# A change to a kernel

A Trainium2 kernel in Tile. Each change is traced through the code before it is run; then its result is given, and at the end why.

## The inputs

From the reference program:

~~~python
kernel_name = 'mk_adj_resnorm_d2_adj_512_2eb7de'
def setup_inputs(seed: int = 0):
    np.random.seed(seed)
    _w = jnp.asarray
    def _rec_inputs():
        import jax
        import jax.numpy as jnp
        _gk = jax.random.key(seed)
        x = -0.000929 + 1 * jax.random.normal(jax.random.fold_in(_gk, 1), (32, 512, 512), jnp.float32)
        _a = jax.random.bernoulli(jax.random.fold_in(_gk, 2), 0.03125, (512, 512))
        adj = _a.astype(jnp.int32)
        return x, adj
    x, adj = _rec_inputs()
    def _L0_gnn_setup():
        import jax, jax.numpy as jnp
        import numpy as np
        B, K, DIN, DOUT = (32, 64, 512, 512)
        key = jax.random.key(seed)
        k1, k2, k3, k4 = jax.random.split(key, 4)
        x = jax.random.normal(k1, (B, K, DIN), dtype=jnp.float32)
        adj = jax.random.randint(k2, (K, K), 0, 2, dtype=jnp.int32)
        W = jax.random.normal(k3, (DOUT, 2 * DIN), dtype=jnp.float32) * 0.02
        b = jax.random.normal(k4, (DOUT,), dtype=jnp.float32) * 0.02
        return {'x': x, 'adj': adj, 'W': W, 'b': b}
    _L0_gnn_all = _L0_gnn_setup()
    _L0_gnn_in = {k: v for k, v in _L0_gnn_all.items() if k in ('W', 'b', )}
    del _L0_gnn_all
    def _L1_gnn_setup():
        import jax, jax.numpy as jnp
        import numpy as np
        D_MODEL = 512
        NUM_HEADS = 8
        D_HEAD = D_MODEL // NUM_HEADS
        B, N = (4, 2048)
        key = jax.random.key(seed)
        ks = jax.random.split(key, 10)
        s = 1.0 / np.sqrt(D_MODEL)
        inp = {'h': jax.random.normal(ks[0], (B, N, D_MODEL), dtype=jnp.float32), 'adj': jax.random.randint(ks[1], (N, N), 0, 2, dtype=jnp.int32), 'Wq': jax.random.uniform(ks[2], (D_MODEL, D_MODEL), jnp.float32, -s, s), 'bq': jax.random.uniform(ks[3], (D_MODEL,), jnp.float32, -s, s), 'Wk': jax.random.uniform(ks[4], (D_MODEL, D_MODEL), jnp.float32, -s, s), 'bk': jax.random.uniform(ks[5], (D_MODEL,), jnp.float32, -s, s), 'Wv': jax.random.uniform(ks[6], (D_MODEL, D_MODEL), jnp.float32, -s, s), 'bv': jax.random.uniform(ks[7], (D_MODEL,), jnp.float32, -s, s), 'Wo': jax.random.uniform(ks[8], (D_MODEL, D_MODEL), jnp.float32, -s, s), 'bo': jax.random.uniform(ks[9], (D_MODEL,), jnp.float32, -s, s)}
        return inp
    _L1_gnn_all = _L1_gnn_setup()
    _L1_gnn_in = {k: v for k, v in _L1_gnn_all.items() if k in ('Wq', 'bq', 'Wk', 'bk', 'Wv', 'bv', 'Wo', 'bo', )}
    del _L1_gnn_all
    return {
        "x": x,
        "adj": adj,
        "L0_gnn_W": _L0_gnn_in["W"],
        "L0_gnn_b": _L0_gnn_in["b"],
        "L1_gnn_Wq": _L1_gnn_in["Wq"],
        "L1_gnn_bq": _L1_gnn_in["bq"],
        "L1_gnn_Wk": _L1_gnn_in["Wk"],
        "L1_gnn_bk": _L1_gnn_in["bk"],
        "L1_gnn_Wv": _L1_gnn_in["Wv"],
        "L1_gnn_bv": _L1_gnn_in["bv"],
        "L1_gnn_Wo": _L1_gnn_in["Wo"],
        "L1_gnn_bo": _L1_gnn_in["bo"],
    }
~~~

## The kernel

This version passes the check below.

~~~python
from contextlib import ExitStack
from types import SimpleNamespace
import concourse.bass as bass
import concourse.tile as tile
from concourse import mybir
from concourse.masks import make_identity
from concourse._compat import with_exitstack
FT = mybir.dt.float32
FR = mybir.dt.float32r
BF = mybir.dt.bfloat16
I32 = mybir.dt.int32
AF = mybir.ActivationFunctionType
OP = mybir.AluOpType
AX = mybir.AxisListType
P = 128
H = 8
EPS = 1e-5
BIG = 1e30
SAFE = 1e18
@with_exitstack
def gnn_attention_kernel(
    ctx: ExitStack,
    tc: tile.TileContext,
    x: bass.AP,
    adj: bass.AP,
    wiT: bass.AP,
    wjT: bass.AP,
    b0: bass.AP,
    wqT: bass.AP,
    bq: bass.AP,
    wkT: bass.AP,
    bk: bass.AP,
    wvT: bass.AP,
    bv: bass.AP,
    woT: bass.AP,
    bo: bass.AP,
    out: bass.AP,
):
    nc = tc.nc
    B, N, D = x.shape
    NC = N // P
    DC = D // P
    HP = H // 2
    HD = D // H
    Q = N // 2
    QSCALE = HD ** -0.5
    assert N == 512 and D == 512 and HD == 64
    const = ctx.enter_context(tc.tile_pool(name="const", bufs=1))
    psum = ctx.enter_context(tc.tile_pool(name="psum", bufs=2, space=bass.MemoryType.PSUM))
    dram = ctx.enter_context(tc.tile_pool(name="dram", bufs=1, space=bass.MemoryType.DRAM))
    ctx.enter_context(tc.manual_schedule())
    fast = ctx.enter_context(ExitStack())
    pools = SimpleNamespace(work=fast.enter_context(tc.tile_pool(name="work", bufs=2)))
    def work(shape, name, bufs, dtype=FT):
        return pools.work.tile(shape, dtype, name=name, bufs=bufs)
    def big():
        return work([P, 4, N], "big", 6)
    def mm_tile(bank):
        return psum.tile([P, 512], FT, name="mm" + bank, bufs=1)
    def ov_tile():
        return psum.tile([P, 512], FT, name="ov", bufs=2)
    def sc_tile():
        return psum.tile([P, 2, N], FT, name="sc", bufs=2)
    def turn_tile():
        return sc_tile()[:, 0, :]
    XT, XD, AX_T, HT, MV = {}, {}, {}, {}, {}
    QT, KT, V, OT = {}, {}, {}, {}
    TX, TA, TH, TO = {}, {}, {}, {}
    def rows(ap):
        return ap.rearrange("(c p) d -> p c d", p=P)
    def load_x(b):
        XT[b] = work([P, NC, D], "xh", 3)
        nc.sync.dma_start(XT[b], rows(x[b]))
    def load_row(name, src):
        t = const.tile([P, D], FT, name=name)
        nc.gpsimd.dma_start(t, bass.AP(tensor=src.tensor, offset=src.offset, ap=[[0, P], [1, D]]))
        return t
    def load_col(name, src):
        t = const.tile([P, DC], FT, name=name)
        nc.gpsimd.dma_start(t, src)
        return t
    def load_w(t, src, eng):
        eng.dma_start(t, rows(src))
        return t
    adj_i = work([P, NC, N], "big", 6, I32)
    nc.sync.dma_start(adj_i, rows(adj))
    wo = work([P, NC, D], "xh", 3)
    load_x(0)
    W = {}
    W["wj"] = load_w(big(), wjT, nc.scalar)
    W["wi"] = load_w(big(), wiT, nc.scalar)
    W["wv"] = load_w(work([P, NC, D], "v", 2), wvT, nc.sync)
    W["wq"] = load_w(work([P, NC, D], "v", 2), wqT, nc.scalar)
    ident = const.tile([P, P], FT, name="ident")
    make_identity(nc, ident)
    ones = const.tile([P, P], FT, name="ones")
    nc.gpsimd.memset(ones, 1.0)
    mhalf = const.tile([P, 1], FT, name="mhalf")
    nc.gpsimd.memset(mhalf, -0.5)
    b0_r = load_row("b0_r", b0)
    bo_r = load_row("bo_r", bo)
    bq_c = load_col("bq_c", bq)
    bk_c = load_col("bk_c", bk)
    bv_c = const.tile([P, DC], FT, name="bv_c")
    nc.gpsimd.dma_start(bv_c, bv.rearrange("(c p) -> p c", p=P))
    nc.gpsimd.tensor_scalar(bq_c, bq_c, QSCALE, 1.0, op0=OP.mult, op1=OP.mult)
    adj_f = big()
    nc.vector.tensor_copy(adj_f, adj_i)
    def turned(adj_f, t):
        for jc in range(NC):
            pt = turn_tile()
            for ic in range(NC):
                nc.tensor.transpose(pt[:, ic * P:(ic + 1) * P], adj_f[:, ic, jc * P:(jc + 1) * P], ident)
            nc.scalar.copy(t[:, jc, :], pt)
        return t
    adjT = turned(adj_f, big())
    W["wk"] = load_w(big(), wkT, nc.sync)
    W["wo"] = load_w(wo, woT, nc.sync)
    load_x(1)
    deg_c = const.tile([P, NC], FT, name="deg_c")
    nc.vector.reduce_sum(deg_c, adj_f, axis=AX.X)
    deg_r = const.tile([P, N], FT, name="deg_r")
    pd = mm_tile("a")
    for jc in range(NC):
        nc.tensor.matmul(pd, ones, adjT[:, jc, :], start=(jc == 0), stop=(jc == NC - 1))
    nc.scalar.copy(deg_r, pd)
    told = const.tile([P, B * HP + 1], FT, name="told")
    adjR = const.tile([P, NC, N], FR, name="adjR")
    nc.scalar.copy(adjR, adjT)
    SPLIT = {}
    def split(b, dc):
        xs = XT[b][:, :, dc * P:(dc + 1) * P]
        hi = work([P, NC, P], "xhi", 2, FR)
        lo = work([P, NC, P], "xlo", 2, FR)
        nc.scalar.copy(hi, xs)
        nc.gpsimd.tensor_sub(lo, xs, hi.bitcast(FT))
        SPLIT[b, dc] = (hi, lo)
    def ahead(b):
        split(b, 0)
        split(b, 1)
    ahead(0)
    RING = 12
    WS = {}
    def ring_tile():
        return work([P, 2, Q], "ring", RING)
    def combine(name, eng):
        w = W[name]
        if name == "wq":
            nc.scalar.mul(w, w, QSCALE)
        a11, a12, a21, a22 = [w[:, 2 * j:2 * j + 2, Q * i:Q * i + Q] for i in range(2) for j in range(2)]
        s1, s2, s3, s4, n22 = [ring_tile() for _ in range(5)]
        eng.tensor_tensor(s1, a21, a22, op=OP.add)
        eng.tensor_tensor(s2, s1, a11, op=OP.subtract)
        eng.tensor_tensor(s4, a12, s2, op=OP.subtract)
        eng.tensor_tensor(s3, a11, a21, op=OP.subtract)
        nc.scalar.mul(n22, a22, -1.0)
        for i, t in ((1, a11), (2, a12), (6, s2), (7, s3), (4, n22), (5, s1), (3, s4)):
            WS[name, i] = dram.tile([P, 2, Q], FT, name=f"{name}_{i}")
            nc.sync.dma_start(WS[name, i], t)
    KEYS, TILES = [], []
    ring = SimpleNamespace(used=0)
    def prefetch():
        while len(TILES) < min(len(KEYS), ring.used + RING):
            t = ring_tile()
            nc.sync.dma_start(t, WS[KEYS[len(TILES)]])
            TILES.append(t)
    def take(key):
        t = TILES[ring.used]
        assert KEYS[ring.used] == key
        ring.used += 1
        return t
    def ln_stats(mv, y):
        st = work([P, 6], "st", 4)
        nc.vector.bn_stats(st, y)
        nc.vector.bn_aggr(mv[:, 0:2], st)
        nc.gpsimd.tensor_scalar(mv[:, 2:3], mv[:, 1:2], EPS, 1.0, op0=OP.add, op1=OP.mult)
        nc.gpsimd.tensor_tensor(mv[:, 3:4], mv[:, 2:3], mhalf, OP.pow)
        nc.gpsimd.tensor_scalar(mv[:, 4:5], mv[:, 0:1], mv[:, 3:4], -1.0, op0=OP.mult, op1=OP.mult)
    def ln_apply(mv, y):
        nc.scalar.activation(y, y, AF.Identity, bias=mv[:, 4:5], scale=mv[:, 3:4])
    def stats(b, half):
        for ic in range(2 * half, 2 * half + 2):
            MV[b, ic] = work([P, 5], "mv", 12)
            ln_stats(MV[b, ic], XT[b][:, ic, :])
    def apply(b, half):
        for ic in range(2 * half, 2 * half + 2):
            ln_apply(MV.pop((b, ic)), XT[b][:, ic, :])
    def l0_gather(b, dc, adjT=None):
        xt = XT[b]
        if dc == 0:
            XD[b] = big()
            AX_T[b] = big()
        pt = turn_tile()
        for jc in range(NC):
            nc.tensor.transpose(pt[:, jc * P:(jc + 1) * P], xt[:, jc, dc * P:(dc + 1) * P], ident)
        nc.vector.tensor_mul(XD[b][:, dc, :], pt, deg_r)
        pm = mm_tile("b")
        if adjT is None:
            parts = SPLIT.pop((b, dc))
            for w in range(2):
                for jc in range(NC):
                    nc.tensor.matmul(pm, parts[w][:, jc, :], adjR[:, jc, :],
                                     start=(w == 0 and jc == 0), stop=(w == 1 and jc == NC - 1))
        else:
            for jc in range(NC):
                nc.tensor.matmul(pm, xt[:, jc, dc * P:(dc + 1) * P], adjT[:, jc, :],
                                 start=(jc == 0), stop=(jc == NC - 1))
        nc.scalar.copy(AX_T[b][:, dc, :], pm)
        if adjT is None and dc + 2 < DC:
            split(b, dc + 2)
    def base(b, half):
        for ic in range(2 * half, 2 * half + 2):
            y = XT[b][:, ic, :]
            nc.vector.scalar_tensor_tensor(y, b0_r, deg_c[:, ic:ic + 1], y, op0=OP.mult, op1=OP.add)
    def l0_norm(b, ic):
        y = XT[b][:, ic, :]
        if ic == 0:
            HT[b] = big()
        pt = turn_tile()
        for dc in range(DC):
            nc.tensor.transpose(pt[:, dc * P:(dc + 1) * P], y[:, dc * P:(dc + 1) * P], ident)
        nc.scalar.copy(HT[b][:, :, ic * P:(ic + 1) * P], pt.rearrange("p (c i) -> p c i", c=DC))
    def add_bo(b, half):
        for ic in range(2 * half, 2 * half + 2):
            y = XT[b][:, ic, :]
            nc.gpsimd.tensor_add(y, y, bo_r)
    def quarter(src, j, n):
        return src[:, 2 * j:2 * j + 2, Q * n:Q * n + Q]
    def ot_quarter(b):
        return lambda j, n: OT[b, j][:, :, Q * n:Q * n + Q]
    def combos(T, b, quarters, which, part=None):
        if b not in T:
            T[b] = big().rearrange("p t (c i) -> p t c i", c=2)
        c = slice(0, Q) if part is None else slice(part * P, part * P + P)
        t1, t2, t3, t4 = [T[b][:, i, :, c] for i in range(4)]
        b11, b12, b21, b22 = [quarters(j, n)[:, :, c] for j in range(2) for n in range(2)]
        for i in which:
            dst, p, q = {1: (t1, b12, b11), 2: (t2, b22, t1), 3: (t3, b22, b12), 4: (t4, t2, b21)}[i]
            nc.gpsimd.tensor_tensor(dst, p, q, op=OP.subtract)
    GROUP = {1: "X", 2: "X", 6: "Y", 7: "Y", 4: "Y", 5: "Z", 3: "Z"}
    OPEN = {}
    NAMES = {"l0": ("wi", "wj"), "pj": ("wo",), "v": ("wv",), "q": ("wq",), "k": ("wk",)}
    def sources(kind, b):
        if kind == "l0":
            return [(lambda j, n: quarter(XD[b], j, n), TX[b] if b in TX else None),
                    (lambda j, n: quarter(AX_T[b], j, n), TA[b] if b in TA else None)]
        if kind == "pj":
            return [(ot_quarter(b), TO[b] if b in TO else None)]
        return [(lambda j, n: quarter(HT[b], j, n), TH[b] if b in TH else None)]
    def piece(kind, b, i, bank):
        g = GROUP[i]
        first = (kind, b, g) not in OPEN
        if first:
            OPEN[kind, b, g] = mm_tile(bank)
        pm = OPEN[kind, b, g]
        terms = []
        for name, (quarters, T) in zip(NAMES[kind], sources(kind, b)):
            a = {1: (0, 0), 2: (1, 0), 3: (1, 1)}.get(i)
            terms.append((take((name, i)), quarters(*a) if a else T[:, {5: 0, 6: 1, 7: 2, 4: 3}[i]]))
        for c in range(2):
            for n, (w, t) in enumerate(terms):
                for kc in range(2):
                    cut = slice(c * P, (c + 1) * P)
                    lhs, rhs = (w[:, kc, cut], t[:, kc, :]) if kind in "qk" else (t[:, kc, cut], w[:, kc, :])
                    nc.tensor.matmul(pm[:, c * Q:(c + 1) * Q], lhs, rhs, start=first,
                                     stop=(kc == 1 and n == len(terms) - 1), skip_group_check=True)
                    first = False
        prefetch()
        pm = pm.rearrange("p (c i) -> p c i", c=2)
        if i == 1:
            p1 = OPEN[kind, b, "p1"] = work([P, 2, Q], "p1", 3)
            nc.scalar.copy(p1, pm)
        p1 = OPEN[kind, b, "p1"]
        f, n = {1: (0, 0), 2: (0, 0), 6: (0, 1), 3: (0, 1), 4: (1, 0), 7: (1, 1), 5: (1, 1)}[i]
        if kind in ("l0", "pj"):
            y = XT[b]
            if i == 1:
                for n, f in ((1, 0), (1, 1), (0, 1)):
                    d = quarter(y, n, f)
                    nc.gpsimd.tensor_tensor(d, d, p1, op=OP.add)
            else:
                d = quarter(y, n, f)
                nc.vector.tensor_tensor(d, d, pm, op=OP.add)
        elif kind == "v":
            if i == 1:
                V[b] = work([P, NC, D], "v", 2)
            d = quarter(V[b], n, f)
            if i == 2:
                nc.scalar.copy(d, pm)
            elif i in (6, 7, 4):
                nc.vector.tensor_tensor(d, pm, p1, op=OP.add)
            elif i != 1:
                nc.vector.tensor_tensor(d, d, pm, op=OP.add)
        else:
            T, bias = (QT, bq_c) if kind == "q" else (KT, bk_c)
            if i != 1 and (b, f) not in T:
                T[b, f] = work([P, 2, N], kind, 3)
            if i in (6, 7):
                nc.vector.tensor_tensor(T[b, f][:, :, Q * n:Q * n + Q], pm, p1, op=OP.add)
            elif i != 1:
                for c in range(2):
                    d = T[b, f][:, c, Q * n:Q * n + Q]
                    bc = bias[:, 2 * f + c:2 * f + c + 1]
                    if i == 2:
                        nc.scalar.activation(d, pm[:, c, :], AF.Identity, bias=bc, scale=1.0)
                    else:
                        o = p1[:, c, :] if i == 4 else d
                        nc.vector.scalar_tensor_tensor(d, pm[:, c, :], bc, o, op0=OP.add, op1=OP.add)
    E, ES, PV, RL = {}, {}, {}, {}
    def scores(b, hp, kc):
        ps = sc_tile()
        for s in range(2):
            r = slice(s * HD, (s + 1) * HD)
            nc.tensor.matmul(ps[:, s, :], KT[b, hp // 2][r, hp % 2, kc * P:(kc + 1) * P],
                             QT[b, hp // 2][r, hp % 2, :], start=True, stop=True)
        e = E[kc] = work([P, 2, N], "e", 4)
        nc.scalar.activation(ps, ps, AF.Exp)
        nc.vector.tensor_tensor(e, ps, edge[:, kc:kc + 1, :].to_broadcast([P, 2, N]), op=OP.mult)
    def presum(hp, half):
        if half == 0:
            ES[hp] = work([P, 2, N], "es", 1)
            nc.gpsimd.tensor_add(ES[hp], E[0], E[1])
        else:
            for kc in (2, 3):
                nc.vector.tensor_add(ES[hp], ES[hp], E[kc])
    def values(b, hp, half):
        if half == 0:
            PV[hp] = ov_tile()
        for kc in range(2 * half, 2 * half + 2):
            for s in range(2):
                c0 = hp * P + s * HD
                nc.tensor.matmul(PV[hp][s * HD:(s + 1) * HD, :], V[b][:, kc, c0:c0 + HD], E[kc][:, s, :],
                                 start=(kc == 0), stop=(kc == NC - 1))
    def sums(b, hp):
        pl = ov_tile()
        for s in range(2):
            nc.tensor.matmul(pl[s * HD:(s + 1) * HD, :], ones[:, :HD], ES[hp][:, s, :], start=True, stop=True)
        RL[hp] = (pl, work([P, N], "rl", 1))
    def invert(b, hp, part):
        pl, rl = RL[hp]
        c = slice(part * P, (part + 1) * P)
        nc.vector.reciprocal(rl[:, c], pl[:, c])
    def tell(b, hp):
        pl, rl = RL[hp]
        j = b * HP + hp
        nc.vector.tensor_tensor_reduce(pl, pl, rl, 1.0, 0.0, OP.add, OP.add, told[:, j:j + 1])
    def scale(b, hp):
        if hp % 2 == 0:
            OT[b, hp // 2] = work([P, 2, N], "oT", 3)
        nc.vector.tensor_mul(OT[b, hp // 2][:, hp % 2, :], PV[hp], RL[hp][1])
    def rest(b, hp):
        return [(invert, b, hp, c) for c in range(4)] + [(tell, b, hp), (scale, b, hp)]
    def store(b):
        nc.sync.dma_start(rows(out[b]), XT.pop(b))
    PC, TR, GA = 1.73, 0.44, 1.9
    FLUSH = (0.0, None)
    def z(f, *a):
        return (0.0, f, *a)
    def pc(kind, b, i, bank):
        return (2 * PC if kind == "l0" else PC, piece, kind, b, i, bank)
    ORDER = (1, 2, 6, 7, 4, 5, 3)
    ALONE = ((1, "a"), (6, "b"), (2, "a"), (7, "b"), (5, "a"), (4, "b"), (3, "a"))
    def phase_a(n):
        g = [(TR + GA, l0_gather, n, dc) for dc in range(DC)] if n < B else []
        k = [pc("k", n - 1, i, "a") for i in ORDER[2:]] if n > 0 else []
        res = []
        for i in range(max(len(g), len(k))):
            res += k[i:i + 1] + g[i:i + 1]
            if i == 1 and g:
                res += [z(combos, TX, n, lambda j, m: quarter(XD[n], j, m), (1,)),
                        z(combos, TA, n, lambda j, m: quarter(AX_T[n], j, m), (1,))]
        if g:
            res += [z(combos, TX, n, lambda j, m: quarter(XD[n], j, m), (2,)),
                    z(combos, TA, n, lambda j, m: quarter(AX_T[n], j, m), (2,)),
                    z(base, n, 0),
                    z(combos, TX, n, lambda j, m: quarter(XD[n], j, m), (3, 4)),
                    z(combos, TA, n, lambda j, m: quarter(AX_T[n], j, m), (3, 4)),
                    z(base, n, 1)]
        return res
    def project(m, i):
        res = [pc("pj", m, i, "b")]
        if i == 1:
            res = [z(combos, TO, m, ot_quarter(m), (1,))] + res
        if i == 2:
            res = [FLUSH] + res + [z(combos, TO, m, ot_quarter(m), (2, 3, 4))]
        return res
    def phase_b(n):
        m = n - 2
        if n >= B:
            res = []
            for i, bank in ALONE:
                if i == 6:
                    res += [FLUSH, z(combos, TO, m, ot_quarter(m), (1, 2, 3, 4))]
                res.append(pc("pj", m, i, bank))
            return res + [z(stats, m, 0), z(stats, m, 1), z(apply, m, 0), z(apply, m, 1), z(store, m)]
        if m < 0:
            res = []
            for i, bank in ALONE:
                res.append(pc("l0", n, i, bank))
                if i == 4:
                    res += [z(stats, n, 0)]
            return res + [z(apply, n, 0), z(stats, n, 1)]
        res = []
        for i in ORDER:
            res.append(pc("l0", n, i, "a"))
            if i == 4:
                res.append(z(stats, n, 0))
            if i == 5:
                res.append(z(stats, m, 0))
            if i == 3:
                res.append(z(stats, n, 1))
            res += project(m, i)
            if i == 4:
                res.append(z(apply, n, 0))
            if i == 3:
                res.append(z(apply, m, 0))
        return res
    def phase_c(n):
        m = n - 2
        norm = [(TR, l0_norm, n, ic) for ic in range(NC)]
        h = lambda j, i: quarter(HT[n], j, i)
        res = [norm[0], norm[1], z(apply, n, 1), z(add_bo, n, 0), pc("v", n, 1, "a")]
        if m >= 0:
            res += [z(stats, m, 1)]
        res += [pc("q", n, 1, "b"), pc("v", n, 2, "a"), pc("q", n, 2, "b")]
        if m >= 0:
            res += [z(apply, m, 1)]
        res += [norm[2], z(combos, TH, n, h, (1, 2), 0), pc("k", n, 1, "a"), norm[3], z(combos, TH, n, h, (1, 2), 1),
                z(combos, TH, n, h, (3, 4), 0), z(combos, TH, n, h, (3, 4), 1), z(add_bo, n, 1), pc("k", n, 2, "a")]
        if m >= 0:
            res += [z(store, m)]
        for i in ORDER[2:]:
            res += [pc("v", n, i, "a"), pc("q", n, i, "b")]
            if i == 4 and n + 1 < B and n > 0:
                res += [z(load_x, n + 1)]
        if n + 1 < B:
            res += [z(ahead, n + 1)]
        return res
    PERIODS = [phase_a(0) + phase_b(0) + phase_c(0) + phase_a(1)]
    PERIODS += [phase_b(n) + phase_c(n) + phase_a(n + 1) for n in range(1, B)]
    PERIODS += [phase_b(B) if B > 1 else [], phase_b(B + 1)]
    for f in sum(PERIODS, []):
        if f[1] is piece:
            KEYS.extend((name, f[4]) for name in NAMES[f[2]])
    def run(f):
        f[1](*f[2:])
    combine("wj", nc.gpsimd)
    combine("wi", nc.vector)
    edge = const.tile([P, NC, N], BF, name="edge")
    nc.vector.tensor_scalar(edge, adjT, 0.0, None, op0=OP.not_equal)
    nc.vector.tensor_tensor(adj_f, adjT, adjR.bitcast(FT), op=OP.not_equal)
    nc.vector.reduce_sum(told[:, B * HP:], adj_f.rearrange("p c i -> p (c i)"), axis=AX.X)
    nc.vector.tensor_scalar(told[:, B * HP:], told[:, B * HP:], 2.0 * SAFE, None, op0=OP.mult)
    combine("wv", nc.gpsimd)
    combine("wq", nc.vector)
    combine("wk", nc.gpsimd)
    pd = mm_tile("b")
    bv_w = work([P, DC, P], "big", 6)
    for dc in range(DC):
        nc.vector.tensor_scalar(bv_w[:, dc, :], ones, bv_c[:, dc:dc + 1], None, op0=OP.mult)
        nc.tensor.matmul(pd, bv_w[:, dc, :], W["wo"][:, dc, :], start=(dc == 0), stop=(dc == DC - 1))
    nc.vector.tensor_add(bo_r, bo_r, pd)
    combine("wo", nc.vector)
    prefetch()
    for f in PERIODS[0]:
        run(f)
    STEPS = 2 * HP
    for n in range(1, B + 2):
        b = n - 1
        todo = PERIODS[n]
        total, done, at = sum(f[0] for f in todo), 0.0, 0
        extra = []
        for step in range(STEPS):
            if b < B:
                hp, half = divmod(step, 2)
                scores(b, hp, 2 * half)
                scores(b, hp, 2 * half + 1)
                if step > 0:
                    ph, phalf = divmod(step - 1, 2)
                    values(b, ph, phalf)
                    if phalf == 1:
                        sums(b, ph)
                        extra = rest(b, ph)
            if step == 0 and b > 0:
                values(b - 1, HP - 1, 1)
                sums(b - 1, HP - 1)
                extra = rest(b - 1, HP - 1)
            late = [(presum, hp, half)] if b < B else []
            while at < len(todo) and done < total * (step + 1) / STEPS - 1e-6:
                if todo[at] is FLUSH:
                    while extra:
                        g = extra.pop(0)
                        g[0](*g[1:])
                else:
                    run(todo[at])
                done += todo[at][0]
                at += 1
                if todo[at - 1][0] > 0.0:
                    for g in late + (extra if step == 0 else extra[:1]):
                        g[0](*g[1:])
                    late, extra = [], [] if step == 0 else extra[1:]
            for g in late + extra:
                g[0](*g[1:])
            extra = []
        for f in todo[at:]:
            if f is not FLUSH:
                run(f)
    tot = const.tile([P, 1], FT, name="tot")
    nc.vector.reduce_sum(tot, told, axis=AX.X)
    pd = mm_tile("a")
    nc.tensor.matmul(pd[:, 0:1], ones, tot, start=True, stop=True)
    nc.vector.tensor_scalar(tot, pd[:, 0:1], SAFE, None, op0=OP.is_lt)
    again = const.tile([P, 1], I32, name="again")
    nc.vector.tensor_scalar(again, tot, -1.0, 1.0, op0=OP.mult, op1=OP.add)
    fast.close()
    flag = nc.values_load(again[0:1, 0:1], min_val=0, max_val=1)
    with tc.If(flag > 0), tc.tile_pool(name="general", bufs=1) as pools.work:
        wi, wj, wv, wq, wk, wo = [load_w(work([P, DC, D], f"w{i}", 1), src, nc.sync)
                                  for i, src in enumerate((wiT, wjT, wvT, wqT, wkT, woT))]
        adj_i = work([P, NC, N], "big", 6, I32)
        nc.sync.dma_start(adj_i, rows(adj))
        adj_f = big()
        nc.vector.tensor_copy(adj_f, adj_i)
        adj_t = turned(adj_f, work([P, NC, N], "adj_t", 1))
        bias_m = work([P, NC, N], "bias_m", 1)
        nc.vector.tensor_scalar(bias_m, adj_i, 0.0, -BIG, op0=OP.is_equal, op1=OP.mult)
        any_c = work([P, NC], "any_c", 1)
        nan_c = work([P, NC], "nan_c", 1)
        nc.vector.reduce_max(any_c, bias_m, axis=AX.X)
        nc.vector.tensor_scalar(any_c, any_c, 0.0, None, op0=OP.is_equal)
        nc.vector.reciprocal(nan_c, any_c)
        nc.vector.tensor_scalar(nan_c, nan_c, 0.0, None, op0=OP.mult)
        def product(terms):
            pm = mm_tile("a")
            for i, (lhs, rhs) in enumerate(terms):
                nc.tensor.matmul(pm, lhs, rhs, start=(i == 0), stop=(i == len(terms) - 1))
            return pm
        with tc.For_i(0, B, 1) as b:
            g = "general"
            xt = XT[g] = work([P, NC, D], "xh", 1)
            nc.sync.dma_start(xt, x[bass.ds(b, 1)].rearrange("o (c p) d -> p (o c) d", p=P))
            for dc in range(DC):
                l0_gather(g, dc, adj_t)
            base(g, 0)
            base(g, 1)
            for ic in range(NC):
                c = slice(ic * P, (ic + 1) * P)
                pm = product([(src[:, dc, c], w[:, dc, :]) for src, w in ((XD[g], wi), (AX_T[g], wj)) for dc in range(DC)])
                nc.vector.tensor_add(xt[:, ic, :], xt[:, ic, :], pm)
            for half in range(2):
                stats(g, half)
                apply(g, half)
            for ic in range(NC):
                l0_norm(g, ic)
            for half in range(2):
                add_bo(g, half)
            V[g] = work([P, NC, D], "v", 1)
            for ic in range(NC):
                c = slice(ic * P, (ic + 1) * P)
                nc.vector.tensor_copy(V[g][:, ic, :], product([(HT[g][:, dc, c], wv[:, dc, :]) for dc in range(DC)]))
            for hp in range(HP):
                c = slice(hp * P, (hp + 1) * P)
                qt, kt = work([P, N], "q", 1), work([P, N], "k", 1)
                for t, w, bias, by in ((qt, wq, bq_c, QSCALE), (kt, wk, bk_c, 1.0)):
                    pm = product([(w[:, dc, c], HT[g][:, dc, :]) for dc in range(DC)])
                    nc.scalar.activation(t, pm, AF.Identity, bias=bias[:, hp:hp + 1], scale=by)
                OT[g, hp] = work([P, N], "oT", HP)
                for qb in range(NC):
                    ps = sc_tile()
                    pr = work([P, 2, N], "pr", 1)
                    sm = work([P, 8], "sm", 1)
                    pT = work([P, 2, NC, P], "pT", 1)
                    for s in range(2):
                        r = slice(s * HD, (s + 1) * HD)
                        nc.tensor.matmul(ps[:, s, :], qt[r, qb * P:(qb + 1) * P], kt[r, :], start=True, stop=True)
                    for s in range(2):
                        nc.vector.tensor_tensor_reduce(pr[:, s, :], ps[:, s, :], bias_m[:, qb, :], 1.0, -3.0e38,
                                                       OP.add, OP.max, sm[:, s:s + 1])
                    nc.vector.tensor_scalar(sm[:, 2:4], sm[:, 0:2], -1.0, nan_c[:, qb:qb + 1],
                                            op0=OP.mult, op1=OP.add)
                    for s in range(2):
                        nc.scalar.activation(pr[:, s, :], pr[:, s, :], AF.Exp, bias=sm[:, 2 + s:3 + s], scale=1.0,
                                             accum_out=sm[:, 4 + s:5 + s])
                    nc.vector.reciprocal(sm[:, 6:8], sm[:, 4:6])
                    for s in range(2):
                        nc.vector.tensor_scalar(pr[:, s, :], pr[:, s, :], sm[:, 6 + s:7 + s], None, op0=OP.mult)
                        pt = mm_tile("b")
                        for kc in range(NC):
                            nc.tensor.transpose(pt[:, kc * P:(kc + 1) * P], pr[:, s, kc * P:(kc + 1) * P], ident)
                        nc.vector.tensor_copy(pT[:, s].rearrange("p c i -> p (c i)"), pt)
                    pm = ov_tile()
                    for kc in range(NC):
                        for s in range(2):
                            c0 = hp * P + s * HD
                            nc.tensor.matmul(pm[s * HD:(s + 1) * HD, :P], V[g][:, kc, c0:c0 + HD], pT[:, s, kc, :],
                                             start=(kc == 0), stop=(kc == NC - 1))
                    nc.scalar.copy(OT[g, hp][:, qb * P:(qb + 1) * P], pm[:, :P])
            for ic in range(NC):
                c = slice(ic * P, (ic + 1) * P)
                pm = product([(OT[g, hp][:, c], wo[:, hp, :]) for hp in range(HP)])
                nc.vector.tensor_add(xt[:, ic, :], xt[:, ic, :], pm)
            for half in range(2):
                stats(g, half)
                apply(g, half)
            nc.sync.dma_start(out[bass.ds(b, 1)].rearrange("o (c p) d -> p (o c) d", p=P), XT.pop(g))
def kernel(**inputs):
    import numpy as _np
    import concourse.bacc as _bacc
    import concourse.tile as _tile
    from concourse import mybir as _mybir
    from concourse.bass_utils import run_bass_kernel_spmd as _run
    a = {k: _np.asarray(v) for k, v in inputs.items()}
    D = a["x"].shape[-1]
    W = a["L0_gnn_W"]
    laid = {
        "x": a["x"],
        "adj": a["adj"],
        "wiT": W[:, :D].T,
        "wjT": W[:, D:].T,
        "b0": a["L0_gnn_b"],
        "wqT": a["L1_gnn_Wq"].T,
        "bq": a["L1_gnn_bq"].reshape(-1, 128).T,
        "wkT": a["L1_gnn_Wk"].T,
        "bk": a["L1_gnn_bk"].reshape(-1, 128).T,
        "wvT": a["L1_gnn_Wv"].T,
        "bv": a["L1_gnn_bv"],
        "woT": a["L1_gnn_Wo"].T,
        "bo": a["L1_gnn_bo"],
    }
    nc = _bacc.Bacc("TRN2", target_bir_lowering=False, num_devices=1)
    arrays, args = {}, []
    for name, v in laid.items():
        v = _np.ascontiguousarray(v)
        arrays[f"in_{name}_dram"] = v
        args.append(nc.dram_tensor(f"in_{name}_dram", v.shape, _mybir.dt.from_np(v.dtype), kind="ExternalInput").ap())
    args.append(nc.dram_tensor("out_0_dram", a["x"].shape, _mybir.dt.float32, kind="ExternalOutput").ap())
    with _tile.TileContext(nc) as tc:
        gnn_attention_kernel(tc, *args)
    r = _run(nc, [arrays], core_ids=[0])
    return r.results[0]["out_0_dram"]
~~~

## The check

Each version is built for the chip and then run in the instruction-level simulator with its race detector on. The run must end, and the outputs must be finite and agree with the reference within bounds. A version can fail by a data race, a semaphore race, a deadlock, NaN or inf, wrong values, a read of memory that it has not written, or a refusal by the build. The simulator fills memory that was never written with NaN and refuses most reads of bytes that still belong to an earlier tile. Tile gives a tile its slot at its first write; tiles of one tag take their slots in the order in which the code first writes them, while other ready work may be reordered; a deadlock over slots is found when the kernel is built.

## Change 1, to the kernel above

~~~diff
--- before.py
+++ after.py
@@ -83,29 +83,30 @@
         eng.dma_start(t, rows(src))
         return t
     adj_i = work([P, NC, N], "big", 6, I32)
-    nc.sync.dma_start(adj_i, rows(adj))
+    for ic in range(NC):
+        nc.sync.dma_start(adj_i[:, ic, :], adj[ic * P:(ic + 1) * P, :])
     wo = work([P, NC, D], "xh", 3)
     load_x(0)
-    W = {}
-    W["wj"] = load_w(big(), wjT, nc.scalar)
-    W["wi"] = load_w(big(), wiT, nc.scalar)
-    W["wv"] = load_w(work([P, NC, D], "v", 2), wvT, nc.sync)
-    W["wq"] = load_w(work([P, NC, D], "v", 2), wqT, nc.scalar)
     ident = const.tile([P, P], FT, name="ident")
     make_identity(nc, ident)
     ones = const.tile([P, P], FT, name="ones")
     nc.gpsimd.memset(ones, 1.0)
     mhalf = const.tile([P, 1], FT, name="mhalf")
     nc.gpsimd.memset(mhalf, -0.5)
+    W = {}
+    W["wj"] = load_w(big(), wjT, nc.sync)
+    W["wi"] = load_w(big(), wiT, nc.sync)
+    W["wv"] = load_w(work([P, NC, D], "v", 2), wvT, nc.sync)
+    W["wq"] = load_w(work([P, NC, D], "v", 2), wqT, nc.sync)
     b0_r = load_row("b0_r", b0)
     bo_r = load_row("bo_r", bo)
     bq_c = load_col("bq_c", bq)
     bk_c = load_col("bk_c", bk)
     bv_c = const.tile([P, DC], FT, name="bv_c")
     nc.gpsimd.dma_start(bv_c, bv.rearrange("(c p) -> p c", p=P))
-    nc.gpsimd.tensor_scalar(bq_c, bq_c, QSCALE, 1.0, op0=OP.mult, op1=OP.mult)
     adj_f = big()
-    nc.vector.tensor_copy(adj_f, adj_i)
+    for ic in range(NC):
+        nc.vector.tensor_copy(adj_f[:, ic, :], adj_i[:, ic, :])
     def turned(adj_f, t):
         for jc in range(NC):
             pt = turn_tile()
@@ -117,8 +118,6 @@
     W["wk"] = load_w(big(), wkT, nc.sync)
     W["wo"] = load_w(wo, woT, nc.sync)
     load_x(1)
-    deg_c = const.tile([P, NC], FT, name="deg_c")
-    nc.vector.reduce_sum(deg_c, adj_f, axis=AX.X)
     deg_r = const.tile([P, N], FT, name="deg_r")
     pd = mm_tile("a")
     for jc in range(NC):
@@ -126,7 +125,9 @@
     nc.scalar.copy(deg_r, pd)
     told = const.tile([P, B * HP + 1], FT, name="told")
     adjR = const.tile([P, NC, N], FR, name="adjR")
-    nc.scalar.copy(adjR, adjT)
+    nc.vector.tensor_copy(adjR, adjT)
+    deg_c = const.tile([P, NC], FT, name="deg_c")
+    nc.vector.reduce_sum(deg_c, adj_f, axis=AX.X)
     SPLIT = {}
     def split(b, dc):
         xs = XT[b][:, :, dc * P:(dc + 1) * P]
@@ -139,24 +140,32 @@
         split(b, 0)
         split(b, 1)
     ahead(0)
+    edge = const.tile([P, NC, N], BF, name="edge")
+    def graph_forms():
+        nc.vector.tensor_tensor(adj_f, adjT, adjR.bitcast(FT), op=OP.not_equal)
+        nc.vector.reduce_sum(told[:, B * HP:], adj_f.rearrange("p c i -> p (c i)"), axis=AX.X)
+        nc.vector.tensor_scalar(told[:, B * HP:], told[:, B * HP:], 2.0 * SAFE, None, op0=OP.mult)
+        nc.vector.tensor_scalar(edge, adjT, 0.0, None, op0=OP.not_equal)
     RING = 12
     WS = {}
     def ring_tile():
         return work([P, 2, Q], "ring", RING)
     def combine(name, eng):
         w = W[name]
-        if name == "wq":
-            nc.scalar.mul(w, w, QSCALE)
         a11, a12, a21, a22 = [w[:, 2 * j:2 * j + 2, Q * i:Q * i + Q] for i in range(2) for j in range(2)]
-        s1, s2, s3, s4, n22 = [ring_tile() for _ in range(5)]
+        s1, s2, s3, s4, n22 = [t[:, c].rearrange("p (c i) -> p c i", c=2)
+                               for t in [work([P, 2, N], "e", 4) for _ in range(3)] for c in range(2)][:5]
         eng.tensor_tensor(s1, a21, a22, op=OP.add)
         eng.tensor_tensor(s2, s1, a11, op=OP.subtract)
         eng.tensor_tensor(s4, a12, s2, op=OP.subtract)
         eng.tensor_tensor(s3, a11, a21, op=OP.subtract)
         nc.scalar.mul(n22, a22, -1.0)
-        for i, t in ((1, a11), (2, a12), (6, s2), (7, s3), (4, n22), (5, s1), (3, s4)):
+        for i, t in ((6, s2), (7, s3), (4, n22), (5, s1), (3, s4)):
             WS[name, i] = dram.tile([P, 2, Q], FT, name=f"{name}_{i}")
             nc.sync.dma_start(WS[name, i], t)
+    for name, src in (("wi", wiT), ("wj", wjT), ("wv", wvT), ("wq", wqT), ("wk", wkT), ("wo", woT)):
+        WS[name, 1] = rows(src)[:, 0:2, 0:Q]
+        WS[name, 2] = rows(src)[:, 2:4, 0:Q]
     KEYS, TILES = [], []
     ring = SimpleNamespace(used=0)
     def prefetch():
@@ -314,7 +323,7 @@
             nc.tensor.matmul(ps[:, s, :], KT[b, hp // 2][r, hp % 2, kc * P:(kc + 1) * P],
                              QT[b, hp // 2][r, hp % 2, :], start=True, stop=True)
         e = E[kc] = work([P, 2, N], "e", 4)
-        nc.scalar.activation(ps, ps, AF.Exp)
+        nc.scalar.activation(ps, ps, AF.Exp, scale=QSCALE)
         nc.vector.tensor_tensor(e, ps, edge[:, kc:kc + 1, :].to_broadcast([P, 2, N]), op=OP.mult)
     def presum(hp, half):
         if half == 0:
@@ -352,6 +361,7 @@
         return [(invert, b, hp, c) for c in range(4)] + [(tell, b, hp), (scale, b, hp)]
     def store(b):
         nc.sync.dma_start(rows(out[b]), XT.pop(b))
+    STEPS = 2 * HP
     PC, TR, GA = 1.73, 0.44, 1.9
     FLUSH = (0.0, None)
     def z(f, *a):
@@ -366,7 +376,9 @@
         res = []
         for i in range(max(len(g), len(k))):
             res += k[i:i + 1] + g[i:i + 1]
-            if i == 1 and g:
+            if n == 0 and i == 3:
+                res += [z(graph_forms)]
+            if i == (3 if n == 0 else 1) and g:
                 res += [z(combos, TX, n, lambda j, m: quarter(XD[n], j, m), (1,)),
                         z(combos, TA, n, lambda j, m: quarter(AX_T[n], j, m), (1,))]
         if g:
@@ -386,16 +398,12 @@
         return res
     def phase_b(n):
         m = n - 2
-        if n >= B:
-            res = []
-            for i, bank in ALONE:
-                if i == 6:
-                    res += [FLUSH, z(combos, TO, m, ot_quarter(m), (1, 2, 3, 4))]
-                res.append(pc("pj", m, i, bank))
-            return res + [z(stats, m, 0), z(stats, m, 1), z(apply, m, 0), z(apply, m, 1), z(store, m)]
         if m < 0:
             res = []
             for i, bank in ALONE:
+                if n == 0:
+                    res += [z(combine, *f) for f in {6: (("wv", nc.vector),), 2: (("wq", nc.vector),),
+                                                     5: (("wk", nc.vector),)}.get(i, ())]
                 res.append(pc("l0", n, i, bank))
                 if i == 4:
                     res += [z(stats, n, 0)]
@@ -412,106 +420,135 @@
             res += project(m, i)
             if i == 4:
                 res.append(z(apply, n, 0))
-            if i == 3:
-                res.append(z(apply, m, 0))
         return res
     def phase_c(n):
         m = n - 2
         norm = [(TR, l0_norm, n, ic) for ic in range(NC)]
         h = lambda j, i: quarter(HT[n], j, i)
-        res = [norm[0], norm[1], z(apply, n, 1), z(add_bo, n, 0), pc("v", n, 1, "a")]
+        res = [z(fold)] if n == 0 else []
+        res += [norm[0], norm[1], z(apply, n, 1), pc("v", n, 1, "a"), pc("q", n, 1, "b")]
         if m >= 0:
             res += [z(stats, m, 1)]
-        res += [pc("q", n, 1, "b"), pc("v", n, 2, "a"), pc("q", n, 2, "b")]
+        res += [norm[2], norm[3], z(combos, TH, n, h, (1, 2)), pc("v", n, 2, "a"), pc("q", n, 2, "b"),
+                pc("k", n, 1, "a"), z(combos, TH, n, h, (3, 4)), z(add_bo, n, 0), z(add_bo, n, 1), pc("k", n, 2, "a")]
         if m >= 0:
-            res += [z(apply, m, 1)]
-        res += [norm[2], z(combos, TH, n, h, (1, 2), 0), pc("k", n, 1, "a"), norm[3], z(combos, TH, n, h, (1, 2), 1),
-                z(combos, TH, n, h, (3, 4), 0), z(combos, TH, n, h, (3, 4), 1), z(add_bo, n, 1), pc("k", n, 2, "a")]
-        if m >= 0:
-            res += [z(store, m)]
+            res += [z(apply, m, 0), z(apply, m, 1), z(store, m)]
         for i in ORDER[2:]:
             res += [pc("v", n, i, "a"), pc("q", n, i, "b")]
-            if i == 4 and n + 1 < B and n > 0:
+            if i == 5 and n + 1 < B and n > 0:
                 res += [z(load_x, n + 1)]
         if n + 1 < B:
             res += [z(ahead, n + 1)]
         return res
+    def fold():
+        combine("wo", nc.vector)
+        pd = mm_tile("b")
+        bv_w = work([P, DC, P], "big", 6)
+        for dc in range(DC):
+            nc.vector.tensor_scalar(bv_w[:, dc, :], ones, bv_c[:, dc:dc + 1], None, op0=OP.mult)
+            nc.tensor.matmul(pd, bv_w[:, dc, :], W["wo"][:, dc, :], start=(dc == 0), stop=(dc == DC - 1))
+        nc.vector.tensor_add(bo_r, bo_r, pd)
+    def by_steps(todo):
+        total, done, at, res = sum(f[0] for f in todo), 0.0, 0, []
+        for step in range(STEPS):
+            res.append([])
+            while at < len(todo) and (done < total * (step + 1) / STEPS - 1e-6 or step == STEPS - 1):
+                res[-1].append(todo[at])
+                done += todo[at][0]
+                at += 1
+        return res
+    def last_steps():
+        m = B - 2
+        p = [pc("pj", m, i, bank) for i, bank in ALONE]
+        c = [z(combos, TO, m, ot_quarter(m), (1, 2)), z(combos, TO, m, ot_quarter(m), (3, 4))]
+        own = [(4 * GA, last_part, hp, 0) for hp in range(3)]
+        return [[z(last_load), p[0], FLUSH] + c, [p[1], p[2]], [p[3], p[4]], [p[5], p[6], z(stats, m, 0), z(stats, m, 1)],
+                [FLUSH, own[0], z(apply, m, 0), z(apply, m, 1), z(store, m)], [own[1]], [FLUSH, own[2]], []]
+    def run(f):
+        f[1](*f[2:])
+    ACC = {}
+    def last_load():
+        W["wo"] = load_w(work([P, NC, D], "xh", 3), woT, nc.sync)
+    def last_part(hp, half):
+        if hp == 0:
+            if half == 0:
+                ACC[0], ACC[1] = mm_tile("a"), mm_tile("b")
+            else:
+                t = sc_tile()
+                ACC[2], ACC[3] = t[:, 0, :], t[:, 1, :]
+        for ic in range(2 * half, 2 * half + 2):
+            nc.tensor.matmul(ACC[ic], OT[B - 1, hp // 2][:, hp % 2, ic * P:(ic + 1) * P], W["wo"][:, hp, :],
+                             start=(hp == 0), stop=(hp == HP - 1))
+    def last_rows(ic):
+        y = XT[B - 1][:, ic, :]
+        nc.vector.tensor_add(y, y, ACC[ic])
+        MV["last", ic] = work([P, 5], "mv", 12)
+        ln_stats(MV["last", ic], y)
+        ln_apply(MV["last", ic], y)
+        nc.sync.dma_start(rows(out[B - 1])[:, ic, :], y)
+    def flags():
+        nc.vector.reduce_sum(tot, told, axis=AX.X)
+        pd = ov_tile()
+        nc.tensor.matmul(pd[:, 0:1], ones, tot, start=True, stop=True)
+        nc.vector.tensor_scalar(tot, pd[:, 0:1], SAFE, None, op0=OP.is_lt)
+        nc.vector.tensor_scalar(again, tot, -1.0, 1.0, op0=OP.mult, op1=OP.add)
     PERIODS = [phase_a(0) + phase_b(0) + phase_c(0) + phase_a(1)]
-    PERIODS += [phase_b(n) + phase_c(n) + phase_a(n + 1) for n in range(1, B)]
-    PERIODS += [phase_b(B) if B > 1 else [], phase_b(B + 1)]
-    for f in sum(PERIODS, []):
+    PERIODS += [by_steps(phase_b(n) + phase_c(n) + phase_a(n + 1)) for n in range(1, B)]
+    PERIODS += [last_steps()]
+    for f in PERIODS[0] + [f for p in PERIODS[1:] for todo in p for f in todo]:
         if f[1] is piece:
             KEYS.extend((name, f[4]) for name in NAMES[f[2]])
-    def run(f):
-        f[1](*f[2:])
+    tot = const.tile([P, 1], FT, name="tot")
+    again = const.tile([P, 1], I32, name="again")
     combine("wj", nc.gpsimd)
     combine("wi", nc.vector)
-    edge = const.tile([P, NC, N], BF, name="edge")
-    nc.vector.tensor_scalar(edge, adjT, 0.0, None, op0=OP.not_equal)
-    nc.vector.tensor_tensor(adj_f, adjT, adjR.bitcast(FT), op=OP.not_equal)
-    nc.vector.reduce_sum(told[:, B * HP:], adj_f.rearrange("p c i -> p (c i)"), axis=AX.X)
-    nc.vector.tensor_scalar(told[:, B * HP:], told[:, B * HP:], 2.0 * SAFE, None, op0=OP.mult)
-    combine("wv", nc.gpsimd)
-    combine("wq", nc.vector)
-    combine("wk", nc.gpsimd)
-    pd = mm_tile("b")
-    bv_w = work([P, DC, P], "big", 6)
-    for dc in range(DC):
-        nc.vector.tensor_scalar(bv_w[:, dc, :], ones, bv_c[:, dc:dc + 1], None, op0=OP.mult)
-        nc.tensor.matmul(pd, bv_w[:, dc, :], W["wo"][:, dc, :], start=(dc == 0), stop=(dc == DC - 1))
-    nc.vector.tensor_add(bo_r, bo_r, pd)
-    combine("wo", nc.vector)
     prefetch()
     for f in PERIODS[0]:
         run(f)
-    STEPS = 2 * HP
-    for n in range(1, B + 2):
+    for n in range(1, B + 1):
         b = n - 1
-        todo = PERIODS[n]
-        total, done, at = sum(f[0] for f in todo), 0.0, 0
         extra = []
         for step in range(STEPS):
-            if b < B:
-                hp, half = divmod(step, 2)
-                scores(b, hp, 2 * half)
-                scores(b, hp, 2 * half + 1)
-                if step > 0:
-                    ph, phalf = divmod(step - 1, 2)
-                    values(b, ph, phalf)
-                    if phalf == 1:
-                        sums(b, ph)
-                        extra = rest(b, ph)
-            if step == 0 and b > 0:
+            hp, half = divmod(step, 2)
+            scores(b, hp, 2 * half)
+            scores(b, hp, 2 * half + 1)
+            if step > 0:
+                ph, phalf = divmod(step - 1, 2)
+                values(b, ph, phalf)
+                if phalf == 1:
+                    sums(b, ph)
+                    extra = rest(b, ph)
+            elif b > 0:
                 values(b - 1, HP - 1, 1)
                 sums(b - 1, HP - 1)
                 extra = rest(b - 1, HP - 1)
-            late = [(presum, hp, half)] if b < B else []
-            while at < len(todo) and done < total * (step + 1) / STEPS - 1e-6:
-                if todo[at] is FLUSH:
-                    while extra:
-                        g = extra.pop(0)
+            late = [(presum, hp, half)]
+            for f in PERIODS[n][step]:
+                if f is FLUSH:
+                    some = len(extra)
+                else:
+                    run(f)
+                    some = 0 if f[0] == 0.0 else len(extra) if step == 0 else max(1, round(f[0] / PC))
+                if some:
+                    for g in late + extra[:some]:
                         g[0](*g[1:])
-                else:
-                    run(todo[at])
-                done += todo[at][0]
-                at += 1
-                if todo[at - 1][0] > 0.0:
-                    for g in late + (extra if step == 0 else extra[:1]):
-                        g[0](*g[1:])
-                    late, extra = [], [] if step == 0 else extra[1:]
+                    late, extra = [], extra[some:]
             for g in late + extra:
                 g[0](*g[1:])
             extra = []
-        for f in todo[at:]:
-            if f is not FLUSH:
-                run(f)
-    tot = const.tile([P, 1], FT, name="tot")
-    nc.vector.reduce_sum(tot, told, axis=AX.X)
-    pd = mm_tile("a")
-    nc.tensor.matmul(pd[:, 0:1], ones, tot, start=True, stop=True)
-    nc.vector.tensor_scalar(tot, pd[:, 0:1], SAFE, None, op0=OP.is_lt)
-    again = const.tile([P, 1], I32, name="again")
-    nc.vector.tensor_scalar(again, tot, -1.0, 1.0, op0=OP.mult, op1=OP.add)
+    values(B - 1, HP - 1, 1)
+    sums(B - 1, HP - 1)
+    for hp in range(HP - 1):
+        last_part(hp, 1)
+    for g in rest(B - 1, HP - 1):
+        if g[0] is not tell:
+            g[0](*g[1:])
+    for ic in range(2):
+        last_part(HP - 1, ic)
+    tell(B - 1, HP - 1)
+    for ic in range(NC):
+        last_rows(ic)
+    flags()
     fast.close()
     flag = nc.values_load(again[0:1, 0:1], min_val=0, max_val=1)
     with tc.If(flag > 0), tc.tile_pool(name="general", bufs=1) as pools.work:
@@ -530,6 +567,8 @@
         nc.vector.tensor_scalar(any_c, any_c, 0.0, None, op0=OP.is_equal)
         nc.vector.reciprocal(nan_c, any_c)
         nc.vector.tensor_scalar(nan_c, nan_c, 0.0, None, op0=OP.mult)
+        bq_s = work([P, DC], "bq_s", 1)
+        nc.vector.tensor_scalar(bq_s, bq_c, QSCALE, None, op0=OP.mult)
         def product(terms):
             pm = mm_tile("a")
             for i, (lhs, rhs) in enumerate(terms):
@@ -561,7 +600,7 @@
             for hp in range(HP):
                 c = slice(hp * P, (hp + 1) * P)
                 qt, kt = work([P, N], "q", 1), work([P, N], "k", 1)
-                for t, w, bias, by in ((qt, wq, bq_c, QSCALE), (kt, wk, bk_c, 1.0)):
+                for t, w, bias, by in ((qt, wq, bq_s, QSCALE), (kt, wk, bk_c, 1.0)):
                     pm = product([(w[:, dc, c], HT[g][:, dc, :]) for dc in range(DC)])
                     nc.scalar.activation(t, pm, AF.Identity, bias=bias[:, hp:hp + 1], scale=by)
                 OT[g, hp] = work([P, N], "oT", HP)
~~~

### Trace

1. Hunks in order.
 - adj is loaded and cast in four row blocks (`adj_i`, `adj_f`, tag "big").
 - Weight loads move to nc.sync, after ident/ones.
 - The scaling of `bq_c` and `wq` by QSCALE goes; `scale=QSCALE` enters the Exp.
 - `adjR` is written by VectorE, and `deg_c` moves after it.
 - `edge`, the adjR test and the last `told` column move into `graph_forms`.
 - `combine` scratch moves from tag "ring" to tag "e" (3 tiles per call). WS keys 1 and 2 become views of the inputs.
 - wv, wq, wk combines move into phase_b(0). wo and the bias fold move into `fold`, in phase_c(0).
 - phase_c is reordered; `by_steps` replaces the running division.
 - The last period is `last_steps`, `last_part` (mm a, mm b, one sc tile), `last_rows` and `flags` (ov tile).
 - The general branch gains `bq_s`.

2. Tag "big", 6 slots. First writes: adj_i, wj, wi, adj_f, adjT, wk fill all six. Does XD[0] find a slot? adj_i ends with the four casts, and wj and wi end in the combines issued before PERIODS[0], so XD[0], AX_T[0] and TX[0] have three. TA[0] is the seventh live claim unless adj_f and adjT are finished. In phase_a(0) the list at i == 3 is gather 3, `z(graph_forms)`, then the combos, and the combos condition is `3 if n == 0 else 1`. graph_forms is the last reader of adj_f and adjT, so TA[0] follows a release that stands earlier in the code. Live after that: wk, XD, AX, TX, TA, which is five. bv_w comes after the l0 pieces and after combine("wk"). For n > 0 the peak is HT, TH, XD, AX, TX, TA, six. No cycle.

3. Tag "e", 4 slots. Each combine first writes t0 (s1), t1 (s4), t2 (n22), and views come as s1,s2 | s3,s4 | n22. `t[:, c]` is [P,512], viewed as 2 x 256, which is [P,2,Q] like a21. The second combine's t1 needs a slot that the first combine held, such as t0's, whose last readers are the DMAs of s2 and s1, already written above it. All six combines precede the first `scores` of period 1. Closed.

4. WS views. The list runs i outer, j inner, so a11 = w[:,0:2,0:Q] and a12 = w[:,2:4,0:Q]. `rows(src)[:, 0:2, 0:Q]` and `[:, 2:4, 0:Q]` match.

5. Is a WS key fetched before it exists? KEYS 0-13 are wi/wj; 14-19 are v1 q1 v2 q2 k1 k2, all input views; 20,21 are v6 q6. The first prefetch takes 0-11, after both combines. ALONE order is 1,6,2,7,5,4,3, two keys per piece: after piece 5, used = 10 and keys 20,21 are read. wv was combined before piece 6, wq before piece 2. k6 is key 30, fetched once used = 19 (after k1); wk was combined before piece 5. wo keys start in period 2, after fold. Period lists and KEYS share one order, so the assert in `take` holds.

6. Tags "v" and "xh". V[0] is written at v2 of phase_c(0), after combine wv; V[1] takes wq's slot. xh holds XT0, wo, XT1; XT2 is loaded in phase_c(1), after fold. Later `store(n-2)` stands before `load_x(n+1)`. At the end XT30 and XT31 are live, and XT29 was stored in phase_c(31), so `last_load` gets the third slot.

7. Tag "q", 3 slots: QT[n,1] needs QT[n-1,0] free, whose last read is in step 3. In period 1 the total cost is about 71.7, 8.96 per step; q7 starts near 24.2 + 1.76 + 15.6 = 41.5, which is step 4. In a middle period it is 53.6 of 83.8, step 5. In period 31 it is 53.6 of 74.4, also step 5. No wait on a later read.

8. The reordered phase_c. v1, q1, v2, q2, k1, k2 read only columns 0:256 of HT, or quarter rows with n = 0, from norm[0] and norm[1]. combos (1,2) subtract b12, from norm[2] and norm[3], which now stand before it; those follow apply(n,1). add_bo follows every norm, and fold updates bo_r first. Bank a holds v's X group until v2, before k1; k's group closes at k2, before v6. Tag p1 holds v, q, k: three. MV peaks well under 12.

9. Scaling: QT and bq are both unscaled, and exp(scale*ps) gives exp(q·k/8), since the Trainium skill says ACTIVATE computes func(scale*in + bias). The general branch uses bq_s with scale QSCALE, equal to the earlier product. Closed by `(qt, wq, bq_s, QSCALE)`.

10. adjR by VectorE: SBUF to SBUF, float32 to FR, legal memory for that engine. Inputs are 0 and 1, and graph_forms compares the result with adjT. deg_c reads adj_f before graph_forms overwrites it. edge is written before period 1's scores.

11. Last period, b = 31. The list has 8 entries for STEPS = 8. Step 0: p[0] needs OT[30,0]; having positive cost at step 0, it runs every extra, including scale(30,3), before combos read OT[30,1]. The seven pieces finish by step 3, so mm a and mm b are free when own[0] takes them in step 4. own[0] reads hp 0 (scaled in step 2), own[1] in step 5 reads hp 1 (step 4), and own[2] in step 6 follows a FLUSH that runs scale(31,2).

12. After the loop. Is ACC[2] with ACC[3] one bank? sc is [P,2,512] fp32, 4 KiB, so each half is a 2 KiB bank, and PSUM stays 2+2+4 = 8 banks. The skill says `first_mm` clears the whole bank over the written quadrants; each ACC has its own bank, with start at hp 0 and stop at hp 3. scale(31,3) precedes last_part(3, 0) and (3, 1). rhs `W["wo"][:, hp, :]` is chunk hp of woT, matching OT's features. last_rows adds ACC to XT[31], which has add_bo already.

13. told: 128 tell columns plus the last one. Is one skipped? The filter drops tell for (31,3), but `tell(B - 1, HP - 1)` runs before flags. ov for flags takes PV[3]'s slot, released by scale. tot and again are first written in flags, before values_load.

14. es and late: presum runs in its own step in every branch, by `late + extra[:some]` or the closing loop, after sums of the previous hp. bq_s adds 32 bytes per partition (16 of data, padded). The helpers (`fold`, `flags`, `tot`) are bound before they are called.

15. Nothing found fails. The riskiest new access is TA[0] in a full "big" tag, closed by `res += [z(graph_forms)]` standing before the delayed combos; next is ACC on OT[31,1], closed by the FLUSH before own[2]. What remains is undisplayed builder behaviour. The forecast is a pass.

Verdict before the run: it passes the check (chance of passing: 85 in 100).

### Result

The version passed the check. It also gave the right result on a Trainium2 chip.

## Why change 1 passed

A near version deadlocked:

~~~text
DeadlockException: Deadlock detected!
Tile mmb_547 (needed by I-550, InstMatmult from kernel.py::449) is waiting for a slot of tag 'mmb' (without tag= or offset=, a tile's tag is its name) of pool 'psum' (bufs=1); all of that tag's slots are held by mmb_520.
Tile ring_577 (needed by I-578, InstDMACopy from kernel.py::174) is waiting for a slot of tag 'ring' (without tag= or offset=, a tile's tag is its name) of pool 'work' (bufs=12); all of that tag's slots are held by ring_389, ring_391, ring_402, ring_404, ring_434, ring_436, ring_447, ring_449, ring_474, ring_476, ring_515, ring_525.
[cut]
~~~

From that version to this one:

~~~diff
--- before.py
+++ after.py
@@ -426,9 +426,8 @@
         norm = [(TR, l0_norm, n, ic) for ic in range(NC)]
         h = lambda j, i: quarter(HT[n], j, i)
-        res = [norm[0], norm[1], z(apply, n, 1), pc("v", n, 1, "a"), pc("q", n, 1, "b")]
+        res = [z(fold)] if n == 0 else []
+        res += [norm[0], norm[1], z(apply, n, 1), pc("v", n, 1, "a"), pc("q", n, 1, "b")]
         if m >= 0:
             res += [z(stats, m, 1)]
-        if n == 0:
-            res += [z(combine, "wo", nc.vector), z(fold)]
         res += [norm[2], norm[3], z(combos, TH, n, h, (1, 2)), pc("v", n, 2, "a"), pc("q", n, 2, "b"),
                 pc("k", n, 1, "a"), z(combos, TH, n, h, (3, 4)), z(add_bo, n, 0), z(add_bo, n, 1), pc("k", n, 2, "a")]
@@ -443,4 +442,5 @@
         return res
     def fold():
+        combine("wo", nc.vector)
         pd = mm_tile("b")
         bv_w = work([P, DC, P], "big", 6)
~~~

The change moves the bias fold into `phase_c(0)`, and `fold` takes `pd = mm_tile("b")`, a tag with one slot (`bufs=1`). The slot must be free there. `res = [z(fold)] if n == 0 else []` puts the fold before `pc("q", n, 1, "b")`. The previous user of bank b is layer 0's Y group, whose last piece in `ALONE` is `(4, "b")`, already run. Bank b is therefore idle, and the fold's last reader, `nc.vector.tensor_add(bo_r, bo_r, pd)`, stands before q1 claims it.

In the near version the fold stood after q1 and before q2. Piece q1 opens group X through `OPEN[kind, b, g] = mm_tile(bank)`, and q2 accumulates into that tile. The fold's matmul then needs the slot, while q2, written after it, must finish before the slot is released. The message shows this: `mmb_547`, needed by an InstMatmult, waits on `mmb_520`; counted from the header `@@ -443,4 +442,5 @@`, line 449 of the near version is the fold's matmul, so `mmb_547` is the fold's `pd`, and the claim of that tag written just before it is q's open group. The `ring_577` wait is likely a consequence, since pieces behind the blocked matmul hold ring tiles.

The rule comes from the code (`bufs=1` under `tc.manual_schedule()`) and from the message. In the original kernel the fold ran before `PERIODS[0]`, when no group was open.

The trace in hindsight. The forecast was right. No single step decided it: the steps close many risks but omit the nearest one. Step 8 follows bank a through v1, v2, k1 and k2 and says only that "fold updates bo_r first"; the claim of bank b by `fold` against q's open X group is never tested. Step 15 names TA[0] and then ACC as riskiest, while the near version broke on tag mmb. The pass settles the doubts over big, e, xh and q slots as the build and simulator see them, and the chip run gave the right result. Step 15 leaves undisplayed builder behaviour open; the build now answers that for this version only.

To carry over. When a block that takes a PSUM tile from a one-slot tag is moved into a list of pieces, check that no accumulation group opened on that tag still has a later piece after the insertion point.
